# A change to a kernel

A Trainium2 kernel in raw Bass for eight cores. Each change is traced through the code before it is run; then its result is given, and at the end why.

## The inputs

From the reference program:

~~~python
kernel_name = 'mk_seq_preln_d1_jaxref_1024_e91f5b'
~~~

The reference program's inputs, by name, type and shape, before any split over the cores:

~~~text
L0_attn_x: float32 [8, 2048, 1024]
L0_attn_time_decay: float32 [1024]
L0_attn_time_first: float32 [1024]
L0_attn_time_mix_k: float32 [1, 1, 1024]
L0_attn_time_mix_v: float32 [1, 1, 1024]
L0_attn_time_mix_r: float32 [1, 1, 1024]
L0_attn_W_key: float32 [1024, 1024]
L0_attn_W_value: float32 [1024, 1024]
L0_attn_W_receptance: float32 [1024, 1024]
L0_attn_W_output: float32 [1024, 1024]
L0_ffn_router_w: float32 [1024, 16]
L0_ffn_router_bias: float32 [16]
L0_ffn_expert_gate_w: float32 [15, 1024, 512]
L0_ffn_expert_up_w: float32 [15, 1024, 512]
L0_ffn_expert_down_w: float32 [15, 512, 1024]
L0_ffn_conv_w: float32 [512, 1024, 3]
L0_ffn_shared_up_w: float32 [1024, 512]
L0_ffn_shared_down_w: float32 [512, 1024]
~~~

## The kernel

This version passes the check below. Parts that the changes do not touch are left out, as marked.

~~~python
import numpy as np
import concourse.bass as bass
import concourse.mybir as mybir
from concourse.bass_utils import run_bass_kernel_spmd
from contextlib import ExitStack
F32 = mybir.dt.float32
BF16 = mybir.dt.bfloat16
I32 = mybir.dt.int32
U32 = mybir.dt.uint32
AF = mybir.ActivationFunctionType
OP = mybir.AluOpType
AX = mybir.AxisListType
B, T, C = 8, 2048, 1024
CC = 8
NT = T // 128
NCH = 4
NU = NCH * CC
NE = 15
I = 512
ICC = 4
EPS = 1e-5
CAP = 320
NS = NE * CAP
PASSES = -(-T // CAP)
TOKTILES = [(o, min(128, CAP - o)) for o in range(0, CAP, 128)]
NTT = len(TOKTILES)
NCOL = NE * NTT
NTAB = 128 * NCOL
S_LAST = NCH - 1
NW = 4
CASTED = (2, 3, 5, 6, 8, 9, 11, 12, 14)
CAST_UNITS = range(6, 24)
NY = 6
WO_AT = {1: [(0, 0)], 2: [(0, 1)], 3: [(1, 0)], 4: [(1, 1)], 5: [(2, 0), (2, 1)], 6: [(3, 0)], 7: [(3, 1)]}
class Done:
    def __init__(self, sem, ms, px):
        self.sem, self.ms, self.px, self.v = sem, ms, px, 0
    def __call__(self, inst, key=None):
        inst.then_inc(self.sem, 1)
        self.v += 1
        if key is not None:
            self.ms[self.px + ":" + key] = self.v
def stages():
    s = lambda q, ic: (("S", q), ic)
    out = [("ln2", 11), ("g", s(0, 0)), ("T2", 11), ("u", s(0, 0)), ("lg", 2),
           ("g", s(0, 1)), ("wo", 12), ("u", s(0, 1)), ("rk", 2),
           ("g", s(0, 2)), ("wo", 13), ("ln2", 12), ("u", s(0, 2)),
           ("g", s(0, 3)), ("wo", 14), ("ln2", 13), ("T2", 12), ("u", s(0, 3)),
           ("g", s(1, 0)), ("wo", 15), ("ln2", 14), ("T2", 13), ("u", s(1, 0)),
           ("g", s(1, 1)), ("ln2", 15), ("T2", 14), ("u", s(1, 1)), ("sd", 0),
           ("g", s(1, 2)), ("T2", 15), ("sd", 1), ("u", s(1, 2)), ("lg", 3),
           ("g", s(1, 3)), ("sd", 2), ("rk", 3), ("u", s(1, 3)), ("sd", 3),
           ("g", s(2, 0)), ("sd", 4), ("u", s(2, 0)), ("sd", 5),
           ("g", s(2, 1)), ("sd", 6), ("u", s(2, 1)), ("sd", 7),
           ("g", s(2, 2)), ("u", s(2, 2)), ("g", s(2, 3)), ("u", s(2, 3)),
           ("g", s(3, 0)), ("sd", 8), ("u", s(3, 0)), ("sd", 9),
           ("g", s(3, 1)), ("sd", 10), ("u", s(3, 1)), ("sd", 11),
           ("g", s(3, 2)), ("u", s(3, 2)), ("g", s(3, 3)), ("T", 0), ("u", s(3, 3))]
    for e in range(NE):
        for ic in range(ICC):
            out += [("g", (("E", e), ic)), ("u", (("E", e), ic))]
            if e == 0:
                out.append(("sd", 12 + ic))
        if e + 1 < NE:
            out.append(("T", e + 1))
        out.append(("dn", e))
    return out
def build_one(ms, rec):
    nc = bass.Bass("TRN2", target_bir_lowering=False)
    def MS(key):
        return 1 if rec else ms[key]
    def dram(name, shape, dt=F32, kind="ExternalInput"):
        return nc.dram_tensor(name, shape, dt, kind=kind)
# ... lines 74 to 81 left out
    ew_d = dram("ew", [NE, 128, 3 * 4096])
    cw_d = dram("cw", [ICC, 128, 24 * 128])
    su_d = dram("su", [128, ICC * C])
    sd_d = dram("sd", [128, ICC * C])
    rw_d = dram("rw", [128, CC * 16])
    wb_d = dram("wb_d", [len(CASTED), 128, 3 * 4096], BF16, "Internal")
    ln2_d = dram("ln2_d", [T + CAP, C], BF16, "Internal")
    l2T_d = dram("l2T_d", [NCH, 128, CC * 528], BF16, "Internal")
    tab_d = dram("tab_d", [NTAB + 2 * T, 2], F32, "Internal")
# ... lines 91 to 93 left out
    BASE = 16512
    pos = [BASE]
    def place(name, shape, dt, off=None):
        n = int(np.prod(shape[1:])) * (2 if dt == BF16 else 4)
        if off is None:
            off = pos[0]
            pos[0] += -(-n // 32) * 32
        return nc.alloc_sbuf_tensor_at(name, shape, dt, offset=off), off
    wqkv, o_a = place("wqkv", [128, CC, 3, CC, 128], BF16)
    mix0, o_m0 = place("mix0", [128, 3, CC, 512], BF16)
    mix1, o_m1 = place("mix1", [128, 3, CC, 512], BF16)
    mix = [mix0, mix1]
    wo, o_b = place("wo_sb", [128, CC, C], BF16)
# ... lines 107 to 112 left out
    xr1, _ = place("xr1", [128, C], F32)
    xr = [xr0, xr1]
    ln1tok, _ = place("ln1tok", [128, C], BF16)
    x1r0, o_x1 = place("x1r0", [128, C], F32)
    x1r1, _ = place("x1r1", [128, C], F32)
# ... lines 118 to 120 left out
    PQ1, _ = place("PQ1", [128, 2, 516], F32)
    PQ = [PQ0, PQ1]
    EV = [place(f"EV{i}", [128, 2, 512], F32)[0] for i in range(2)]
    DN, _ = place("DN", [128, 2, 512], F32)
    par, _ = place("par_sb", [128, 40], F32)
    cst, _ = place("cst_sb", [128, 80], F32)
    tri, _ = place("tri_sb", [128, 384], BF16)
    rwS, _ = place("rw_sb", [128, CC, 16], BF16)
    ewt, _ = place("ewt", [128, CC], F32)
    eut, _ = place("eut", [128, CC], F32)
    epst, _ = place("epst", [128, 1], F32)
    car, _ = place("car", [128, CC, 2], F32)
# ... lines 133 to 135 left out
    lg, _ = place("lg", [128, 4, 16], F32)
    m8, _ = place("m8", [128, 4, 8], F32)
    i8, _ = place("i8", [128, 4, 8], U32)
    oh, _ = place("oh", [128, 4, 2, 16], F32)
    ohr, _ = place("ohr", [128, 4, 2, 16], F32)
    ohb, _ = place("ohb", [128, 4, 16], BF16)
    dl, _ = place("dl", [128, 4, 20], F32)
    cnt, _ = place("cnt", [128, 16], F32)
    ssum, _ = place("ssum", [128, 4], F32)
    okt, _ = place("okt", [128, NT, 2], F32)
    kpt, _ = place("kpt", [128, NT, 2], F32)
    slt, _ = place("slt", [128, NT, 2], F32)
    ef, _ = place("ef", [128, NT, 2], F32)
    rk, _ = place("rk", [128, NT, 2], F32)
    tks, _ = place("tks", [128, NT, 2, 2], F32)
    rowi, _ = place("rowi", [128, NT, 2], I32)
    w15, _ = place("w15", [128, NT], F32)
    flg, _ = place("flg", [128, 1], F32)
    flg_i, _ = place("flg_i", [128, 1], I32)
    assert pos[0] <= 212863, pos[0]
    w_off = [o_a + 24576, o_m1, o_m0, o_a]
    wt = [place(f"wt{j}", [128, 3 * 4096], BF16, w_off[j])[0] for j in range(NW)]
    cwS = [place(f"cwS{ic}", [128, 24, 128], BF16, o_m0 + 6144 * ic)[0] for ic in range(ICC)]
    suS, _ = place("suS", [128, ICC, CC, 128], BF16, o_a)
    sdS, _ = place("sdS", [128, ICC, C], BF16, o_a + 8192)
    xg = [place(f"xg{j}", [128, NTT, C], BF16, o_b + 6144 * j)[0] for j in range(2)]
    l2r = [place(f"l2r{j}", [128, C], BF16, o_b + 12288 + 2048 * j)[0] for j in range(2)]
    lnS = [place("lnS0", [128, CC, 528], BF16, o_lt)[0], place("lnS1", [128, CC, 528], BF16, o_x)[0]]
    hS = [place(f"hS{j}", [128, ICC, 512], BF16, o_y0 + 4096 * j)[0] for j in range(2)]
    hE = [place(f"hE{j}", [128, ICC, CAP], BF16, o_y1 + 2560 * j)[0] for j in range(2)]
    tabS, _ = place("tabS", [128, NCOL, 2], F32, o_y1 + 5120)
    idxS, _ = place("idxS", [128, NCOL], I32, o_y1 + 5632)
# ... lines 168 to 171 left out
    fbs, _ = place("fbs", [128, CAP], F32, o_m1)
    fby = [place(f"fby{j}", [128, C], F32, o_m1 + 2048 + 4096 * j)[0] for j in range(3)]
    fbl, _ = place("fbl", [128, C], BF16, o_m1 + 14336)
    fbx = [place(f"fbx{j}", [128, C], F32, o_a + 4096 * j)[0] for j in range(3)]
    fidx, _ = place("fidx", [128, 2, NT], I32, o_a + 12288)
    fidx1, _ = place("fidx1", [128, NT], I32, o_a + 12416)
    fwm, _ = place("fwm", [128, NT, 2], F32, o_a + 12480)
    fz, _ = place("fz", [128, C], F32, o_a + 16384)
    TM = lambda b, cc: par[:, 16 + 8 * b + cc:17 + 8 * b + cc]
    IOTA = cst[:, 0:16]
    RB = cst[:, 16:32]
    TOK = cst[:, 32:48]
    DUMP = cst[:, 48:80].rearrange("p (t k) -> p t k", k=2)
    TRI = tri[:, 0:128]
    ONES = tri[:, 128:256]
    EYE = tri[:, 256:384]
# ... lines 188 to 190 left out
    def lns(q):
        return ln2T if q == S_LAST else lnS[q % 2]
    def xsrc(g):
        return x1r[g - 2] if g in (2, 3) else xr[g % 2]
    def w_gu(e, ic, j):
        return wt[e % NW][:, (2 * ic + j) * C:(2 * ic + j + 1) * C].rearrange("p (k o) -> p k o", k=CC)
    def w_dn(e):
        return wt[e % NW][:, 8192:12288].rearrange("p (k o) -> p k o", k=ICC)
    plan = stages()
    gn = {}
    for what, a in plan:
        if what == "g":
            gn[a] = len(gn)
    with ExitStack() as st:
        sem = lambda n: st.enter_context(nc.semaphore(n))
        ps = st.enter_context(nc.psum_tensor("ps", [128, 8, 512], F32))
        pt = [ps[:, 6 + j, :].bitcast(BF16).rearrange("p (k t) -> p k t", k=CC) for j in range(2)]
        s_pe, s_dv, s_sc, s_pl = sem("s_pe"), sem("s_dv"), sem("s_sc"), sem("s_pl")
# ... lines 209 to 217 left out
        s_cw = [sem(f"s_cw{i}") for i in range(ICC)]
        s_su, s_sd = sem("s_su"), sem("s_sd")
        s_wb = [sem(f"s_wb{i}") for i in range(len(CASTED))]
        s_ew = [[sem(f"s_ew{j}_{p}") for p in range(3)] for j in range(NW)]
        s_eb = [[sem(f"s_eb{j}_{p}") for p in range(3)] for j in range(NW)]
        s_ls = [sem(f"s_ls{i}") for i in range(2)]
        s_l2r = [sem(f"s_l2r{i}") for i in range(2)]
        s_t0, s_tb, s_tab, s_z = sem("s_t0"), sem("s_tb"), sem("s_tab"), sem("s_z")
# ... lines 226 to 228 left out
        PE, DV, SC, PL = Done(s_pe, ms, "t"), Done(s_dv, ms, "v"), Done(s_sc, ms, "s"), Done(s_pl, ms, "p")
        def ytile(e, j):
            return e * NTT + j
        def w_here(eng, e, p):
            nth = len([f for f in range(e % NW, e + 1, NW) if (f in CASTED) == (e in CASTED)])
            eng.wait_ge((s_eb if e in CASTED else s_ew)[e % NW][p], 16 * nth)
        def acc_no(what, a):
            return acc_order.index((what, a))
        acc_order = []
        for what, a in plan:
            if what == "sd":
                acc_order.append(("sd", a))
            if what == "dn":
                acc_order += [("dn", ytile(a, j)) for j in range(NTT)]
        def ring_free(eng, n):
            if n >= NY:
                eng.wait_ge(s_acc[n % NY], 16 * (n // NY))
            elif n >= 4:
                eng.wait_ge(s_pe, MS(f"t:u{gn[(('S', 1), ICC - 1)]}"))
        def acc_all(eng, n):
            for r in range(NY):
                k = (n - r + NY - 1) // NY
                if k > 0:
                    eng.wait_ge(s_acc[r], 16 * k)
        main = ExitStack()
        blk = main.enter_context(nc.Block())
        @blk.tensor
        def _(t):
# ... lines 257 to 274 left out
            def turn1(g):
                t.wait_ge(s_sc, MS(f"s:ln1n{g}"))
                if g >= 1:
                    t.wait_ge(s_dv, MS(f"v:l1t{g - 1}"))
                else:
                    t.wait_ge(s_tri, 16)
                for kc in range(CC):
                    mm = t.transpose(pt[0][:, kc, :], ln1tok[:, 128 * kc:128 * (kc + 1)], EYE)
                PE(mm, f"T1_{g}")
            def turn2(g):
                c, i = g // 4, g % 4
                t.wait_ge(s_sc, MS(f"s:ln2n{g}"))
                if g >= 1:
                    t.wait_ge(s_sc, MS(f"s:l2t{g - 1}"))
                for kc in range(CC):
                    mm = t.transpose(pt[1][:, kc, :], ln2tok[g % 2][:, 128 * kc:128 * (kc + 1)], EYE)
                PE(mm, f"T2_{g}")
            def wo_half(g, h):
                c, i = g // 4, g % 4
                if g == 0 and h == 0:
                    t.wait_ge(s_wo, 16)
                if i == 0 and h == 0:
                    t.wait_ge(s_dv, MS(f"v:y{8 * c + 7}"))
                if g >= 1:
                    t.wait_ge(s_dv, MS(f"v:x1_{g - 1}_{h}"))
                for kc in range(CC):
                    mm = t.matmul(ps[:, 4 + h, :], yT[c % 2][:, kc, 128 * i:128 * (i + 1)],
                                  wo[:, kc, 512 * h:512 * (h + 1)], start=(kc == 0), stop=(kc == CC - 1))
                PE(mm, f"wo{g}_{h}")
            def logits(c):
                if c == 0:
                    t.wait_ge(s_rw, 16)
                t.wait_ge(s_sc, MS(f"s:l2t{4 * c + 3}"))
                t.wait_ge(s_dv, MS(f"v:rkf{c - 1}" if c >= 1 else "v:l1t15"))
                for i in range(4):
                    for kc in range(CC):
                        mm = t.matmul(ps[:, 6, 16 * i:16 * (i + 1)], ln2T[:, kc, 16 + 128 * i:144 + 128 * i],
                                      rwS[:, kc, :], start=(kc == 0), stop=(kc == CC - 1))
                PE(mm, f"lg{c}")
            def ranks(c):
                t.wait_ge(s_dv, MS(f"v:oh{c}"))
                for i in range(4):
                    for j in range(i):
                        t.matmul(ps[:, 6, 16 * i:16 * (i + 1)], ONES, ohb[:, j, :], start=(j == 0), stop=False)
                    t.matmul(ps[:, 6, 16 * i:16 * (i + 1)], TRI, ohb[:, i, :], start=(i == 0), stop=True)
                for j in range(4):
                    mm = t.matmul(ps[:, 6, 64:80], ONES, ohb[:, j, :], start=(j == 0), stop=(j == 3))
                PE(mm, f"rk{c}")
            def gate(a):
# ... lines 324 to 332 left out
                if kind == "S":
                    if q == 0:
                        t.wait_ge(s_cw[ic], 16)
                    if ic == 0 and q < S_LAST:
                        t.wait_ge(s_ls[q % 2], 16 * (q // 2 + 1))
# ... lines 338 to 352 left out
            def up(a):
# ... lines 354 to 363 left out
                for kc in range(CC):
# ... lines 365 to 367 left out
                    else:
                        mm = t.matmul(ps[:, pu, 0:CAP], w_gu(q, ic, 1)[:, kc, :], xgT[q % 2][:, kc, :],
                                      start=(kc == 0), stop=(kc == CC - 1))
                PE(mm, f"u{n}")
            def shared_down(g):
                c, i = g // 4, g % 4
                if g == 0:
                    t.wait_ge(s_sd, 16)
                    t.wait_ge(s_dv, MS("v:x1_15_1"))
                else:
                    t.wait_ge(s_dv, MS(f"v:so{g - 1}"))
                t.wait_ge(s_dv, MS(f"v:h{gn[(('S', c), ICC - 1)]}"))
                for h in range(2):
                    for kc in range(ICC):
                        mm = t.matmul(ps[:, 4 + h, :], hS[c % 2][:, kc, 128 * i:128 * (i + 1)],
                                      sdS[:, kc, 512 * h:512 * (h + 1)], start=(kc == 0), stop=(kc == ICC - 1))
                PE(mm, f"sd{g}")
            def turn_rows(e):
                t.wait_ge(s_xg[e % 2], 16 * NTT * (e // 2 + 1))
                for j, (o, w) in enumerate(TOKTILES):
                    q = ytile(e, j)
                    if q == 0:
                        t.wait_ge(s_dv, MS(f"v:rkf{S_LAST}"))
                    elif q == 1:
                        t.wait_ge(s_sc, MS("s:l2t15"))
# ... lines 393 to 399 left out
            def down(e):
                w_here(t, e, 2)
                t.wait_ge(s_dv, MS(f"v:h{gn[(('E', e), ICC - 1)]}"))
                for j, (o, w) in enumerate(TOKTILES):
                    q = ytile(e, j)
                    for h in range(2):
                        if q == 0:
                            t.wait_ge(s_dv, MS("v:so15"))
                        elif h == 0:
                            t.wait_ge(s_sc, MS(f"s:y{q - 1}"))
                        else:
                            t.wait_ge(s_dv, MS(f"v:yo{q - 1}"))
                        for kc in range(ICC):
                            mm = t.matmul(ps[0:w, 4 + h, :], hE[e % 2][:, kc, o:o + w],
                                          w_dn(e)[:, kc, 512 * h:512 * (h + 1)],
# ... lines 415 to 456 left out
        def _(v):
            def settle():
                v.wait_ge(s_dv, DV.v)
            def stats1(g):
                v.wait_ge((s_x if g < 2 else s_x0)[g % 2], 16)
                for h in range(2):
                    DV(v.bn_stats(bns[g % 2][:, h, :], xsrc(g)[:, 512 * h:512 * (h + 1)]))
                settle()
                if g >= 2:
                    v.wait_ge(s_sc, MS(f"s:ln1n{g - 2}"))
                DV(v.bn_aggr(st1[g % 2][:, 6:8], bns[g % 2][:].rearrange("p a b -> p (a b)")), f"st{g}")
            def land1(g):
                c, i = g // 4, g % 4
                if c >= 1 and i == 0:
                    settle()
                    DV(v.tensor_copy(lnT[:, :, 15:16], lnT[:, :, 527:528]))
                v.wait_ge(s_pe, MS(f"t:T1_{g}"))
                DV(v.tensor_copy(lnT[:, :, 16 + 128 * i:144 + 128 * i], pt[0]), f"l1t{g}")
            def diff(s):
                if s >= 2:
                    v.wait_ge(s_pe, MS(f"t:r{8 * (s - 1) - 1}"))
                v.wait_ge(s_dv, MS(f"v:l1t{4 * s + 3}"))
                DV(v.tensor_tensor(mix[s % 2][:, 2], cur, prev, OP.subtract), f"diff{s}")
            def mixmul(s, b):
                settle()
                for cc in range(CC):
                    DV(v.tensor_scalar(mix[s % 2][:, b, cc, :], mix[s % 2][:, 2, cc, :], TM(b, cc), None, OP.mult))
            def mixadd(s, b):
                settle()
                DV(v.tensor_tensor(mix[s % 2][:, b], mix[s % 2][:, b], prev, OP.add), f"x{'kvr'[b]}{s}")
            def y(n):
                s, d = n // CC, n % CC
                if d == 0 and s >= 2:
                    v.wait_ge(s_pe, MS(f"t:wo{4 * (s - 2) + 3}_1"))
                v.wait_ge(s_sc, MS(f"s:rec{n}"))
                DV(v.tensor_tensor(yT[s % 2][:, d, :], DN[:, 0, :], ps[:, 2 + n % 2, :], OP.mult), f"y{n}")
            def wkv(n):
# ... lines 494 to 515 left out
                v.wait_ge(s_sc, MS(f"s:E{n}"))
                v.wait_ge(s_dv, MS(f"v:dn{n}"))
                DV(v.scalar_tensor_tensor(ps[:, 2 + p, :], ps[:, 2 + p, :], 1.0, DN[:, 1, :], OP.add, OP.mult), f"D{n}")
            def x1add(g, h):
                half = slice(512 * h, 512 * (h + 1))
                v.wait_ge(s_pe, MS(f"t:wo{g}_{h}"))
                v.wait_ge(s_x1l[g % 2], 16 * (g // 2 + 1))
                DV(v.tensor_tensor(x1r[g % 2][:, half], x1r[g % 2][:, half], ps[:, 4 + h, :], OP.add), f"x1_{g}_{h}")
            def top2(c):
                gs = slice(4 * c, 4 * c + 4)
                if c == 0:
                    v.wait_ge(s_cst, 16)
                v.wait_ge(s_pe, MS(f"t:lg{c}"))
                DV(v.tensor_tensor(lg[:], ps[:, 6, 0:64].rearrange("p (a b) -> p a b", a=4),
                                   RB.unsqueeze(1).broadcast_to([128, 4, 16]), OP.add), f"lgev{c}")
# ... lines 531 to 548 left out
            def place_rows(c):
                gs = slice(4 * c, 4 * c + 4)
                v.wait_ge(s_pe, MS(f"t:rk{c}"))
                settle()
                DV(v.tensor_tensor(lg[:], ps[:, 6, 0:64].rearrange("p (a b) -> p a b", a=4),
# ... lines 554 to 588 left out
            def hmul(a):
# ... lines 590 to 594 left out
                if kind == "S":
                    if ic == 0:
                        v.wait_ge(s_pe, MS(f"t:sd{4 * (q - 2) + 3}" if q >= 2 else "t:wo11_1"))
                    DV(v.tensor_tensor(hS[q % 2][:, ic, :], sg[n % 2][:], ps[:, pu, :], OP.mult), f"h{n}")
                else:
                    if ic == 0:
                        v.wait_ge(s_pe, MS(f"t:d{ytile(q - 2, NTT - 1)}_1" if q >= 2 else "t:wo15_1"))
                    DV(v.tensor_tensor(hE[q % 2][:, ic, :], sg[n % 2][:, 0:CAP], ps[:, pu, 0:CAP], OP.mult), f"h{n}")
            def shared_out(g):
                n = acc_no("sd", g)
                v.wait_ge(s_pe, MS(f"t:sd{g}"))
                v.wait_ge(s_l2r[g % 2], 16 * (g // 2 + 1))
                ring_free(v, n)
                DV(v.scalar_tensor_tensor(ysb[n % NY][:], l2r[g % 2][:], w15[:, g:g + 1],
                                          ps[:, 4:6, :].rearrange("p a b -> p (a b)"), OP.mult, OP.add), f"so{g}")
            def land_rows(e):
                for j, (o, w) in enumerate(TOKTILES):
                    q = ytile(e, j)
                    if q % 2 == 1:
                        v.wait_ge(s_pe, MS(f"t:T{q}"))
                        DV(v.tensor_copy(xgT[e % 2][:, :, o:o + w], pt[1][:, :, 0:w]), f"xt{q}")
            def yout(e):
                for j, (o, w) in enumerate(TOKTILES):
                    q = ytile(e, j)
                    n = acc_no("dn", q)
                    v.wait_ge(s_pe, MS(f"t:d{q}_1"))
                    ring_free(v, n)
                    DV(v.tensor_scalar(ysb[n % NY][0:w, 512:1024], ps[0:w, 5, :], tabS[0:w, q, 1:2], None, OP.mult),
                       f"yo{q}")
# ... lines 624 to 665 left out
            for what, a in plan:
# ... lines 667 to 678 left out
                        settle()
                        DV(v.tensor_copy(flg_i[:], flg[:]), "flag")
                elif what == "sd":
                    if a == 4:
                        v.wait_ge(s_tab, 16)
                        DV(v.tensor_copy(idxS[:], tabS[:, :, 0]), "idx")
                    shared_out(a)
                elif what == "T":
                    if a == 0:
                        for i in range(2):
                            v.wait_ge(s_x1s[i], 16 * 8)
# ... lines 690 to 695 left out
        def _(s_):
            def ln_stats(src, scr, junk):
                SC(s_.activation(junk, src, AF.Copy, accum_out=scr[:, 0:1]))
                s_.wait_ge(s_sc, SC.v)
                SC(s_.activation(scr[:, 1:2], scr[:, 0:1], AF.Copy, scale=-1.0 / C))
                s_.wait_ge(s_sc, SC.v)
                SC(s_.activation(junk, src, AF.Square, bias=scr[:, 1:2], accum_out=scr[:, 2:3]))
                s_.wait_ge(s_sc, SC.v)
                SC(s_.activation(scr[:, 3:4], scr[:, 2:3], AF.Ln, scale=1.0 / C, bias=epst[:]))
                s_.wait_ge(s_sc, SC.v)
                SC(s_.activation(scr[:, 4:5], scr[:, 3:4], AF.Exp, scale=-0.5))
                s_.wait_ge(s_sc, SC.v)
                SC(s_.activation(scr[:, 5:6], scr[:, 1:2], AF.Copy, scale=scr[:, 4:5]))
            def first1(g):
                scr = st1[g % 2]
                s_.wait_ge(s_dv, MS(f"v:st{g}"))
                SC(s_.activation(scr[:, 3:4], scr[:, 7:8], AF.Ln, bias=epst[:]))
                SC(s_.activation(scr[:, 1:2], scr[:, 6:7], AF.Copy, scale=-1.0))
                s_.wait_ge(s_sc, SC.v - 1)
                SC(s_.activation(scr[:, 4:5], scr[:, 3:4], AF.Exp, scale=-0.5))
                s_.wait_ge(s_sc, SC.v)
                SC(s_.activation(scr[:, 5:6], scr[:, 1:2], AF.Copy, scale=scr[:, 4:5]))
            def stat1(g):
                s_.wait_ge(s_x[g % 2], 16 * ((g - 4) // 2 + 2))
                s_.wait_ge(s_pe, MS(f"t:T1_{g - 1}"))
                ln_stats(xr[g % 2][:], st1[g % 2], ln1tok[:])
            def norm1(g):
                s_.wait_ge(s_sc, SC.v)
                if g >= 1:
                    s_.wait_ge(s_pe, MS(f"t:T1_{g - 1}"))
                SC(s_.activation(ln1tok[:], xsrc(g)[:], AF.Identity, scale=st1[g % 2][:, 4:5], bias=st1[g % 2][:, 5:6]),
                   f"ln1n{g}")
            def stat2(g):
                s_.wait_ge(s_dv, MS(f"v:x1_{g}_1"))
                if g == 0:
                    s_.wait_ge(s_z, 16 * NTT)
                if g >= 2:
                    s_.wait_ge(s_pe, MS(f"t:T2_{g - 2}"))
                    s_.wait_ge(s_l2s[g % 2], 16 * (g // 2))
                ln_stats(x1r[g % 2][:], st2[g % 2], ln2tok[g % 2][:])
            def norm2(g):
                s_.wait_ge(s_sc, SC.v)
                SC(s_.activation(ln2tok[g % 2][:], x1r[g % 2][:], AF.Identity, scale=st2[g % 2][:, 4:5],
                                 bias=st2[g % 2][:, 5:6]), f"ln2n{g}")
            def land2(g):
                c, i = g // 4, g % 4
                if i == 0 and c >= 1:
                    s_.wait_ge(s_l2T, 16 * c)
                    s_.wait_ge(s_pe, MS(f"t:lg{c - 1}"))
                    s_.wait_ge(s_sc, SC.v)
                    SC(s_.activation(ln2T[:, :, 14:16], ln2T[:, :, 526:528], AF.Copy))
                if g == 0:
                    s_.wait_ge(s_dv, MS("v:halo"))
                s_.wait_ge(s_pe, MS(f"t:T2_{g}"))
                SC(s_.activation(ln2T[:, :, 16 + 128 * i:144 + 128 * i], pt[1], AF.Copy), f"l2t{g}")
            def st_ln2(g):
                s_.wait_ge(s_sc, MS(f"s:ln2n{g}"))
                s_.dma_start(ln2_d[128 * g:128 * (g + 1), :], ln2tok[g % 2][:]).then_inc(s_l2s[g % 2], 16)
            def st_l2T(c):
                s_.wait_ge(s_sc, MS(f"s:l2t{4 * c + 3}"))
                s_.dma_start(l2T_d[c], ln2T[:].rearrange("p k t -> p (k t)")).then_inc(s_l2T, 16)
            def ex_k(n):
                if n >= 2:
                    s_.wait_ge(s_dv, MS(f"v:dn{n - 2}"))
                s_.wait_ge(s_pe, MS(f"t:k{n}"))
                SC(s_.activation(EV[n % 2][:, 1, :], ps[:, 0, :], AF.Exp), f"e{n}")
            def ex_r(n):
                s_.wait_ge(s_pe, MS(f"t:r{n}"))
                SC(s_.activation(ps[:, 2 + n % 2, :], ps[:, 2 + n % 2, :], AF.Exp, scale=-1.0), f"E{n}")
            def rec_(n):
                s_.wait_ge(s_dv, MS(f"v:D{n}"))
                SC(s_.activation(ps[:, 2 + n % 2, :], ps[:, 2 + n % 2, :], AF.Ln))
                s_.wait_ge(s_sc, SC.v)
                SC(s_.activation(ps[:, 2 + n % 2, :], ps[:, 2 + n % 2, :], AF.Exp, scale=-1.0), f"rec{n}")
            def rex(c):
                s_.wait_ge(s_dv, MS(f"v:dl{c}"))
                SC(s_.activation(dl[:, :, 0:17], dl[:, :, 0:17], AF.Exp), f"rex{c}")
            def silu(a):
                n = gn[a]
                if n == 0:
                    s_.wait_ge(s_dv, MS("v:y31"))
                s_.wait_ge(s_pe, MS(f"t:g{n}"))
                if n >= 2:
                    s_.wait_ge(s_dv, MS(f"v:h{n - 2}"))
                w = 512 if a[0][0] == "S" else CAP
                SC(s_.activation(sg[n % 2][:, 0:w], ps[:, 2 * (n % 2), 0:w], AF.Silu), f"si{n}")
            def land_rows(e):
                for j, (o, w) in enumerate(TOKTILES):
                    q = ytile(e, j)
                    if q % 2 == 0:
                        s_.wait_ge(s_pe, MS(f"t:T{q}"))
                        SC(s_.activation(xgT[e % 2][:, :, o:o + w], pt[0][:, :, 0:w], AF.Copy), f"xt{q}")
            def yout(e):
                for j, (o, w) in enumerate(TOKTILES):
                    q = ytile(e, j)
                    n = acc_no("dn", q)
                    s_.wait_ge(s_pe, MS(f"t:d{q}_0"))
                    ring_free(s_, n)
                    SC(s_.activation(ysb[n % NY][0:w, 0:512], ps[0:w, 4, :], AF.Copy, scale=tabS[0:w, q, 1:2]), f"y{q}")
# ... lines 795 to 863 left out
        def _(g_):
            pieces = [(k, p) for k in range(len(CASTED)) for p in range(3)]
            def to_bf16(m):
                k, p = pieces[m]
                g_.dma_start(wb_d[k][:, 4096 * p:4096 * (p + 1)], ew_d[CASTED[k]][:, 4096 * p:4096 * (p + 1)]
                             ).then_inc(s_wb[k], 16)
            def carry(n):
                d, p = n % CC, n % 2
                g_.wait_ge(s_dv, MS(f"v:dn{n}"))
                PL(g_.tensor_copy(car[:, d, :].unsqueeze(2), PQ[p][:, :, 512:513]), f"co{n}")
                if CC <= n + 2 < NU:
                    g_.wait_ge(s_pl, MS(f"p:co{n + 2 - CC}"))
                    PL(g_.tensor_copy(PQ[p][:, :, 0:1], car[:, (n + 2) % CC, :].unsqueeze(2)), f"ci{n + 2}")
            def table(c):
                g_.wait_ge(s_dv, MS(f"v:rows{c}"))
                if c == 0:
                    g_.wait_ge(s_t0, 16)
                for g in range(4 * c, 4 * c + 4):
                    for k in range(2):
                        g_.indirect_dma_start(tab_d[:], bass.IndirectOffsetOnAxis(ap=rowi[:, g, k:k + 1], axis=0),
                                              tks[:, g, k, :], None).then_inc(s_tb, 16)
            def expert_w(e):
                if e in CASTED:
                    return
                for p in range(3):
                    if e <= 1:
                        g_.wait_ge(s_pe, MS("t:r31"))
                    elif p < 2:
                        g_.wait_ge(s_pe, MS(f"t:u{gn[(('E', e - NW), 2 * p + 1)]}"))
                    else:
                        g_.wait_ge(s_pe, MS(f"t:d{ytile(e - NW, NTT - 1)}_1"))
                    g_.dma_start(wt[e % NW][:, 4096 * p:4096 * (p + 1)], ew_d[e][:, 4096 * p:4096 * (p + 1)]
                                 ).then_inc(s_ew[e % NW][p], 16)
            def rows_in(e):
                if e == 0:
                    g_.wait_ge(s_dv, MS("v:idx"))
                    g_.wait_ge(s_pe, MS("t:wo15_1"))
                    for i in range(2):
                        g_.wait_ge(s_l2s[i], 16 * 8)
                if e >= 2:
                    g_.wait_ge(s_pe, MS(f"t:T{ytile(e - 2, NTT - 1)}"))
                for j, (o, w) in enumerate(TOKTILES):
                    q = ytile(e, j)
                    g_.indirect_dma_start(xg[e % 2][0:w, j, :], None, ln2_d[:],
                                          bass.IndirectOffsetOnAxis(ap=idxS[0:w, q:q + 1], axis=0)
                                          ).then_inc(s_xg[e % 2], 16)
            def shared_add(g):
                n = acc_no("sd", g)
                if g == 0:
                    for i in range(2):
                        g_.wait_ge(s_x1s[i], 16 * 8)
                g_.wait_ge(s_dv, MS(f"v:so{g}"))
                g_.dma_start(out_d[128 * g:128 * (g + 1), :], ysb[n % NY][:], accum_op=OP.add).then_inc(s_acc[n % NY], 16)
            def rows_add(e):
                acc_all(g_, acc_no("dn", ytile(e, 0)))
                for j, (o, w) in enumerate(TOKTILES):
                    q = ytile(e, j)
                    n = acc_no("dn", q)
                    g_.wait_ge(s_sc, MS(f"s:y{q}"))
                    g_.wait_ge(s_dv, MS(f"v:yo{q}"))
                    g_.indirect_dma_start(out_d[:], bass.IndirectOffsetOnAxis(ap=idxS[0:w, q:q + 1], axis=0),
                                          ysb[n % NY][0:w, :], None, compute_op=OP.add).then_inc(s_acc[n % NY], 16)
            g_.dma_start(tri[:], tri_d[:]).then_inc(s_tri, 16)
            for i in range(2):
# ... lines 928 to 933 left out
            for n in range(NU):
# ... lines 935 to 938 left out
                if n == 5:
                    g_.dma_start(wo[:].rearrange("p k o -> p (k o)"), wo_d[:]).then_inc(s_wo, 16)
                if n in CAST_UNITS:
                    to_bf16(m)
                    m += 1
                if n == 24:
                    g_.wait_ge(s_pe, MS("t:r23"))
                    for ic in range(ICC):
                        g_.dma_start(cwS[ic][:].rearrange("p k o -> p (k o)"), cw_d[ic]).then_inc(s_cw[ic], 16)
                if n == 27:
                    g_.wait_ge(s_pe, MS("t:r26"))
                    g_.dma_start(suS[:].rearrange("p i k o -> p (i k o)"), su_d[:]).then_inc(s_su, 16)
                    g_.dma_start(sdS[:].rearrange("p k o -> p (k o)"), sd_d[:]).then_inc(s_sd, 16)
                if n < NU - CC:
                    carry(n)
                elif n < NU - 2:
                    carry(n)
                if s >= 2 and d == 7:
                    table(s - 2)
            expert_w(0)
            expert_w(1)
            for what, a in plan:
                if what == "rk":
                    table(a)
                elif what == "sd":
                    shared_add(a)
                    if a == 5:
                        rows_in(0)
                        rows_in(1)
                    if m < len(pieces):
                        to_bf16(m)
                        m += 1
                elif what == "T":
                    if a + 2 < NE:
                        rows_in(a + 2)
                elif what == "dn":
                    rows_add(a)
                    if a + NW < NE:
                        expert_w(a + NW)
            acc_all(g_, len(acc_order))
        @blk.sync
        def _(sy):
            def ld_x(g):
                if g in (2, 3):
                    sy.dma_start(x1r[g - 2][:], x_d[128 * g:128 * (g + 1), :]).then_inc(s_x0[g - 2], 16)
                    return
                if g >= 4:
                    sy.wait_ge(s_sc, MS(f"s:ln1n{g - 2 if g >= 6 else g - 4}"))
                sy.dma_start(xr[g % 2][:], x_d[128 * g:128 * (g + 1), :]).then_inc(s_x[g % 2], 16)
            def ld_x1(g):
                if g < 2:
                    sy.wait_ge(s_sc, MS(f"s:ln1n{g + 2}"))
                else:
                    sy.wait_ge(s_x1s[g % 2], 16 * (g // 2))
                    sy.wait_ge(s_sc, MS(f"s:ln2n{g - 2}"))
                sy.dma_start(x1r[g % 2][:], x_d[128 * g:128 * (g + 1), :]).then_inc(s_x1l[g % 2], 16)
            def st_x1(g):
                sy.wait_ge(s_dv, MS(f"v:x1_{g}_1"))
                sy.dma_start(out_d[128 * g:128 * (g + 1), :], x1r[g % 2][:]).then_inc(s_x1s[g % 2], 16)
            def ld_ls(q):
                sy.wait_ge(s_l2T, 16 * (q + 1))
                if q == 0:
                    sy.wait_ge(s_dv, MS("v:xr3"))
                elif q == 1:
                    sy.wait_ge(s_sc, MS("s:ln1n15"))
                    sy.wait_ge(s_pe, MS("t:T1_15"))
                else:
                    sy.wait_ge(s_pe, MS(f"t:u{gn[(('S', q - 2), ICC - 1)]}"))
                sy.dma_start(lnS[q % 2][:].rearrange("p k t -> p (k t)"), l2T_d[q]).then_inc(s_ls[q % 2], 16)
            def ld_l2r(g):
                if g >= 2:
                    sy.wait_ge(s_dv, MS(f"v:so{g - 2}"))
                else:
                    sy.wait_ge(s_pe, MS("t:wo15_1"))
                sy.dma_start(l2r[g % 2][:], ln2_d[128 * g:128 * (g + 1), :]).then_inc(s_l2r[g % 2], 16)
            def expert_w(e):
                if e not in CASTED:
                    return
                sy.wait_ge(s_wb[CASTED.index(e)], 16 * 3)
                for p in range(3):
                    if e < NW:
                        sy.wait_ge(s_pe, MS(f"t:u{gn[(('S', S_LAST), ICC - 1)]}"))
                        if e == 3:
                            sy.wait_ge(s_pe, MS("t:sd15"))
                    elif p < 2:
                        sy.wait_ge(s_pe, MS(f"t:u{gn[(('E', e - NW), 2 * p + 1)]}"))
                    else:
                        sy.wait_ge(s_pe, MS(f"t:d{ytile(e - NW, NTT - 1)}_1"))
                    sy.dma_start(wt[e % NW][:, 4096 * p:4096 * (p + 1)],
                                 wb_d[CASTED.index(e)][:, 4096 * p:4096 * (p + 1)]).then_inc(s_eb[e % NW][p], 16)
            for g in range(4):
                ld_x(g)
            sy.dma_start(par[:], par_d[:]).then_inc(s_par, 16)
# ... lines 1032 to 1073 left out
            ld_ls(2)
            ld_l2r(0)
            ld_l2r(1)
            ld_l2r(2)
            ld_l2r(3)
            ld_l2r(4)
            sy.wait_ge(s_tb, 16 * 2 * NT)
            sy.wait_ge(s_pe, MS("t:wo15_1"))
            sy.dma_start(tabS[:].rearrange("p a c -> p (a c)"),
                         tab_d[0:NTAB, :].rearrange("(p a) c -> p (a c)", p=128)).then_inc(s_tab, 16)
            for g in range(5, NT):
                ld_l2r(g)
            for e in range(2, NE):
                expert_w(e)
        main.close()
        def landed(eng, s_dma, n):
            eng.wait_ge(s_dma, 16 * n)
            if s_dma is s_fg:
                eng.dma_reset(range(s_dma.num, s_dma.num + 1))
            eng.sem_clear(s_dma)
            nc.all_engine_barrier()
# ... lines 1095 to 1115 left out
        with nc.If(most > CAP):
# ... lines 1117 to 1126 left out
            with nc.Fori(0, PASSES - 1):
# ... lines 1128 to 1132 left out
                for g in range(NT):
                    nc.gpsimd.dma_start(fbl[:], ln2_d[128 * g:128 * (g + 1), :]).then_inc(s_fg, 16)
                    landed(nc.gpsimd, s_fg, 1)
                    for k in range(2):
                        rows = fidx[:, 0, g:g + 1] if k == 0 else fidx1[:, g:g + 1]
                        nc.gpsimd.indirect_dma_start(
                            xg_d[:], bass.IndirectOffsetOnAxis(ap=rows, axis=0),
                            fbl[:], None).then_inc(s_fg, 16)
                        landed(nc.gpsimd, s_fg, 1)
                for e in range(NE):
                    nc.gpsimd.dma_start(wt[0][:], ew_d[e]).then_inc(s_fg, 16)
                    nc.sync.dma_start_transpose(xgT[0][:], xg_d[CAP * e:CAP * (e + 1), :]).then_inc(s_fs, 16)
                    landed(nc.sync, s_fs, 1)
# ... lines 1146 to 1187 left out
def build():
    ms = {}
    build_one(ms, True)
    return build_one(ms, False)
# ... lines 1192 to 1229 left out
def kernel(**inputs):
    nc = build()
    in_maps = make_in_maps(inputs)
    res = run_bass_kernel_spmd(nc, in_maps, core_ids=list(range(B)))
    return np.ascontiguousarray(
        np.stack([res.results[b]["out"][0:T] for b in range(B)], axis=0)).astype(np.float32)
~~~

## The check

Each version is built for the chip and then run in the instruction-level simulator with its race detector on. The run must end, and the outputs must be finite and agree with the reference within bounds. A version can fail by a data race, a semaphore race, a deadlock, NaN or inf, wrong values, a read of memory that it has not written, or a refusal by the build. The simulator fills memory that was never written with NaN and refuses most reads of bytes that still belong to an earlier tile.

## Change 1, to the kernel above

~~~diff
--- before.py
+++ after.py
@@ -28,8 +28,9 @@
 NTAB = 128 * NCOL
 S_LAST = NCH - 1
 NW = 4
-CASTED = (2, 3, 5, 6, 8, 9, 11, 12, 14)
-CAST_UNITS = range(6, 24)
+BUF = [0, 1, 0, 1, 0, 1, 0, 1, 0, 1, 2, 0, 3, 1, 2]
+CASTED = (3, 5, 7, 9, 11, 13)
+CAST_UNITS = [n for n in range(6, 24) if n % 3 != 2]
 NY = 6
 WO_AT = {1: [(0, 0)], 2: [(0, 1)], 3: [(1, 0)], 4: [(1, 1)], 5: [(2, 0), (2, 1)], 6: [(3, 0)], 7: [(3, 1)]}
 class Done:
@@ -42,25 +43,24 @@
             self.ms[self.px + ":" + key] = self.v
 def stages():
     s = lambda q, ic: (("S", q), ic)
-    out = [("ln2", 11), ("g", s(0, 0)), ("T2", 11), ("u", s(0, 0)), ("lg", 2),
-           ("g", s(0, 1)), ("wo", 12), ("u", s(0, 1)), ("rk", 2),
-           ("g", s(0, 2)), ("wo", 13), ("ln2", 12), ("u", s(0, 2)),
-           ("g", s(0, 3)), ("wo", 14), ("ln2", 13), ("T2", 12), ("u", s(0, 3)),
-           ("g", s(1, 0)), ("wo", 15), ("ln2", 14), ("T2", 13), ("u", s(1, 0)),
-           ("g", s(1, 1)), ("ln2", 15), ("T2", 14), ("u", s(1, 1)), ("sd", 0),
-           ("g", s(1, 2)), ("T2", 15), ("sd", 1), ("u", s(1, 2)), ("lg", 3),
-           ("g", s(1, 3)), ("sd", 2), ("rk", 3), ("u", s(1, 3)), ("sd", 3),
-           ("g", s(2, 0)), ("sd", 4), ("u", s(2, 0)), ("sd", 5),
-           ("g", s(2, 1)), ("sd", 6), ("u", s(2, 1)), ("sd", 7),
-           ("g", s(2, 2)), ("u", s(2, 2)), ("g", s(2, 3)), ("u", s(2, 3)),
-           ("g", s(3, 0)), ("sd", 8), ("u", s(3, 0)), ("sd", 9),
-           ("g", s(3, 1)), ("sd", 10), ("u", s(3, 1)), ("sd", 11),
-           ("g", s(3, 2)), ("u", s(3, 2)), ("g", s(3, 3)), ("T", 0), ("u", s(3, 3))]
+    out = [("ln2", 11), ("g", s(0, 0)), ("wo", 12), ("T2", 11), ("u", s(0, 0)),
+           ("wo", 13), ("ln2", 12), ("lg", 2), ("g", s(0, 1)), ("ln2", 13), ("T2", 12), ("u", s(0, 1)),
+           ("rk", 2), ("wo", 14), ("T2", 13), ("g", s(0, 2)), ("ln2", 14), ("wo", 15), ("u", s(0, 2)),
+           ("ln2", 15), ("T2", 14), ("g", s(0, 3)), ("T2", 15), ("u", s(0, 3)), ("lg", 3),
+           ("g", s(1, 0)), ("rk", 3), ("u", s(1, 0)), ("sd", 0),
+           ("g", s(1, 1)), ("sd", 1), ("u", s(1, 1)), ("sd", 2), ("idx", 0),
+           ("g", s(1, 2)), ("sd", 3), ("u", s(1, 2)), ("g", s(1, 3)), ("u", s(1, 3)), ("T", 0)]
     for e in range(NE):
         for ic in range(ICC):
             out += [("g", (("E", e), ic)), ("u", (("E", e), ic))]
             if e == 0:
-                out.append(("sd", 12 + ic))
+                out.append(("sd", 4 + ic))
+            if ic == 1 and e in (4, 5):
+                out += [("sd", 2 * e), ("sd", 2 * e + 1)]
+            if ic == 1 and e in (8, 9):
+                out += [("sd", 2 * e - 4), ("sd", 2 * e - 3)]
+        if e < 8:
+            out += [("g", s(2 + e // 4, e % 4)), ("u", s(2 + e // 4, e % 4))]
         if e + 1 < NE:
             out.append(("T", e + 1))
         out.append(("dn", e))
@@ -153,11 +153,11 @@
     flg, _ = place("flg", [128, 1], F32)
     flg_i, _ = place("flg_i", [128, 1], I32)
     assert pos[0] <= 212863, pos[0]
-    w_off = [o_a + 24576, o_m1, o_m0, o_a]
+    w_off = [o_m0, o_m1, o_a, o_a + 24576]
     wt = [place(f"wt{j}", [128, 3 * 4096], BF16, w_off[j])[0] for j in range(NW)]
-    cwS = [place(f"cwS{ic}", [128, 24, 128], BF16, o_m0 + 6144 * ic)[0] for ic in range(ICC)]
-    suS, _ = place("suS", [128, ICC, CC, 128], BF16, o_a)
-    sdS, _ = place("sdS", [128, ICC, C], BF16, o_a + 8192)
+    cwS = [place(f"cwS{ic}", [128, 24, 128], BF16, o_a + 6144 * ic)[0] for ic in range(ICC)]
+    suS, _ = place("suS", [128, ICC, CC, 128], BF16, o_a + 24576)
+    sdS, _ = place("sdS", [128, ICC, C], BF16, o_a + 24576 + 8192)
     xg = [place(f"xg{j}", [128, NTT, C], BF16, o_b + 6144 * j)[0] for j in range(2)]
     l2r = [place(f"l2r{j}", [128, C], BF16, o_b + 12288 + 2048 * j)[0] for j in range(2)]
     lnS = [place("lnS0", [128, CC, 528], BF16, o_lt)[0], place("lnS1", [128, CC, 528], BF16, o_x)[0]]
@@ -193,9 +193,9 @@
     def xsrc(g):
         return x1r[g - 2] if g in (2, 3) else xr[g % 2]
     def w_gu(e, ic, j):
-        return wt[e % NW][:, (2 * ic + j) * C:(2 * ic + j + 1) * C].rearrange("p (k o) -> p k o", k=CC)
+        return wt[BUF[e]][:, (2 * ic + j) * C:(2 * ic + j + 1) * C].rearrange("p (k o) -> p k o", k=CC)
     def w_dn(e):
-        return wt[e % NW][:, 8192:12288].rearrange("p (k o) -> p k o", k=ICC)
+        return wt[BUF[e]][:, 8192:12288].rearrange("p (k o) -> p k o", k=ICC)
     plan = stages()
     gn = {}
     for what, a in plan:
@@ -230,8 +230,33 @@
         def ytile(e, j):
             return e * NTT + j
         def w_here(eng, e, p):
-            nth = len([f for f in range(e % NW, e + 1, NW) if (f in CASTED) == (e in CASTED)])
-            eng.wait_ge((s_eb if e in CASTED else s_ew)[e % NW][p], 16 * nth)
+            nth = len([f for f in range(e + 1) if BUF[f] == BUF[e] and (f in CASTED) == (e in CASTED)])
+            eng.wait_ge((s_eb if e in CASTED else s_ew)[BUF[e]][p], 16 * nth)
+        def w_free(eng, e, p):
+            f = max([f for f in range(e) if BUF[f] == BUF[e]], default=None)
+            if f is None:
+                if BUF[e] < 2:
+                    eng.wait_ge(s_pe, MS("t:r23" if BUF[e] == 0 else "t:r31"))
+                else:
+                    eng.wait_ge(s_pe, MS(f"t:u{gn[(('S', S_LAST), ICC - 1)]}"))
+                    if BUF[e] == 3:
+                        eng.wait_ge(s_pe, MS("t:sd15"))
+            elif p < 2:
+                eng.wait_ge(s_pe, MS(f"t:u{gn[(('E', f), 2 * p + 1)]}"))
+            else:
+                eng.wait_ge(s_pe, MS(f"t:d{ytile(f, NTT - 1)}_1"))
+        def w_next(what, a):
+            if what == "u" and a == (("S", S_LAST), ICC - 1):
+                return [(BUF.index(2), p) for p in range(3)]
+            if what == "sd" and a == NT - 1:
+                return [(BUF.index(3), p) for p in range(3)]
+            if what == "u" and a[0][0] == "E" and a[1] % 2 == 1:
+                e, p = a[0][1], a[1] // 2
+            elif what == "dn":
+                e, p = a, 2
+            else:
+                return []
+            return [(f, p) for f in range(e + 1, NE) if BUF[f] == BUF[e]][0:1]
         def acc_no(what, a):
             return acc_order.index((what, a))
         acc_order = []
@@ -250,6 +275,8 @@
                 k = (n - r + NY - 1) // NY
                 if k > 0:
                     eng.wait_ge(s_acc[r], 16 * k)
+        def acc_rows(eng, n):
+            acc_all(eng, max([m + 1 for m in range(n) if acc_order[m][0] == "dn"], default=0))
         main = ExitStack()
         blk = main.enter_context(nc.Block())
         @blk.tensor
@@ -369,13 +396,22 @@
                         mm = t.matmul(ps[:, pu, 0:CAP], w_gu(q, ic, 1)[:, kc, :], xgT[q % 2][:, kc, :],
                                       start=(kc == 0), stop=(kc == CC - 1))
                 PE(mm, f"u{n}")
+            def bank_read(h, what, a):
+                before, b = acc_order[acc_no(what, a) - 1]
+                if before == "sd":
+                    t.wait_ge(s_dv, MS(f"v:so{b}"))
+                elif h == 0:
+                    t.wait_ge(s_sc, MS(f"s:y{b}"))
+                else:
+                    t.wait_ge(s_dv, MS(f"v:yo{b}"))
             def shared_down(g):
                 c, i = g // 4, g % 4
                 if g == 0:
                     t.wait_ge(s_sd, 16)
                     t.wait_ge(s_dv, MS("v:x1_15_1"))
                 else:
-                    t.wait_ge(s_dv, MS(f"v:so{g - 1}"))
+                    for h in range(2):
+                        bank_read(h, "sd", g)
                 t.wait_ge(s_dv, MS(f"v:h{gn[(('S', c), ICC - 1)]}"))
                 for h in range(2):
                     for kc in range(ICC):
@@ -403,12 +439,7 @@
                 for j, (o, w) in enumerate(TOKTILES):
                     q = ytile(e, j)
                     for h in range(2):
-                        if q == 0:
-                            t.wait_ge(s_dv, MS("v:so15"))
-                        elif h == 0:
-                            t.wait_ge(s_sc, MS(f"s:y{q - 1}"))
-                        else:
-                            t.wait_ge(s_dv, MS(f"v:yo{q - 1}"))
+                        bank_read(h, "dn", q)
                         for kc in range(ICC):
                             mm = t.matmul(ps[0:w, 4 + h, :], hE[e % 2][:, kc, o:o + w],
                                           w_dn(e)[:, kc, 512 * h:512 * (h + 1)],
@@ -679,10 +710,10 @@
                         settle()
                         DV(v.tensor_copy(flg_i[:], flg[:]), "flag")
                 elif what == "sd":
-                    if a == 4:
-                        v.wait_ge(s_tab, 16)
-                        DV(v.tensor_copy(idxS[:], tabS[:, :, 0]), "idx")
                     shared_out(a)
+                elif what == "idx":
+                    v.wait_ge(s_tab, 16)
+                    DV(v.tensor_copy(idxS[:], tabS[:, :, 0]), "idx")
                 elif what == "T":
                     if a == 0:
                         for i in range(2):
@@ -882,18 +913,12 @@
                     for k in range(2):
                         g_.indirect_dma_start(tab_d[:], bass.IndirectOffsetOnAxis(ap=rowi[:, g, k:k + 1], axis=0),
                                               tks[:, g, k, :], None).then_inc(s_tb, 16)
-            def expert_w(e):
+            def expert_w(e, p):
                 if e in CASTED:
                     return
-                for p in range(3):
-                    if e <= 1:
-                        g_.wait_ge(s_pe, MS("t:r31"))
-                    elif p < 2:
-                        g_.wait_ge(s_pe, MS(f"t:u{gn[(('E', e - NW), 2 * p + 1)]}"))
-                    else:
-                        g_.wait_ge(s_pe, MS(f"t:d{ytile(e - NW, NTT - 1)}_1"))
-                    g_.dma_start(wt[e % NW][:, 4096 * p:4096 * (p + 1)], ew_d[e][:, 4096 * p:4096 * (p + 1)]
-                                 ).then_inc(s_ew[e % NW][p], 16)
+                w_free(g_, e, p)
+                g_.dma_start(wt[BUF[e]][:, 4096 * p:4096 * (p + 1)], ew_d[e][:, 4096 * p:4096 * (p + 1)]
+                             ).then_inc(s_ew[BUF[e]][p], 16)
             def rows_in(e):
                 if e == 0:
                     g_.wait_ge(s_dv, MS("v:idx"))
@@ -912,6 +937,7 @@
                 if g == 0:
                     for i in range(2):
                         g_.wait_ge(s_x1s[i], 16 * 8)
+                acc_rows(g_, n)
                 g_.wait_ge(s_dv, MS(f"v:so{g}"))
                 g_.dma_start(out_d[128 * g:128 * (g + 1), :], ysb[n % NY][:], accum_op=OP.add).then_inc(s_acc[n % NY], 16)
             def rows_add(e):
@@ -942,39 +968,43 @@
                     to_bf16(m)
                     m += 1
                 if n == 24:
-                    g_.wait_ge(s_pe, MS("t:r23"))
-                    for ic in range(ICC):
-                        g_.dma_start(cwS[ic][:].rearrange("p k o -> p (k o)"), cw_d[ic]).then_inc(s_cw[ic], 16)
-                if n == 27:
-                    g_.wait_ge(s_pe, MS("t:r26"))
+                    for p in range(3):
+                        expert_w(0, p)
+                if 25 <= n <= 28:
+                    g_.wait_ge(s_pe, MS(f"t:r{n - 1}"))
+                    g_.dma_start(cwS[n - 25][:].rearrange("p k o -> p (k o)"), cw_d[n - 25]).then_inc(s_cw[n - 25], 16)
+                if n == 30:
+                    g_.wait_ge(s_pe, MS("t:r29"))
                     g_.dma_start(suS[:].rearrange("p i k o -> p (i k o)"), su_d[:]).then_inc(s_su, 16)
-                    g_.dma_start(sdS[:].rearrange("p k o -> p (k o)"), sd_d[:]).then_inc(s_sd, 16)
                 if n < NU - CC:
                     carry(n)
                 elif n < NU - 2:
                     carry(n)
                 if s >= 2 and d == 7:
                     table(s - 2)
-            expert_w(0)
-            expert_w(1)
+            g_.wait_ge(s_pe, MS("t:r30"))
+            g_.dma_start(sdS[:].rearrange("p k o -> p (k o)"), sd_d[:]).then_inc(s_sd, 16)
+            for p in range(3):
+                expert_w(1, p)
             for what, a in plan:
                 if what == "rk":
                     table(a)
                 elif what == "sd":
                     shared_add(a)
-                    if a == 5:
-                        rows_in(0)
-                        rows_in(1)
-                    if m < len(pieces):
-                        to_bf16(m)
-                        m += 1
+                elif what == "idx":
+                    rows_in(0)
+                    rows_in(1)
                 elif what == "T":
                     if a + 2 < NE:
                         rows_in(a + 2)
                 elif what == "dn":
                     rows_add(a)
-                    if a + NW < NE:
-                        expert_w(a + NW)
+                elif what == "u" and a[0][0] == "S" and m < len(pieces):
+                    g_.wait_ge(s_pe, MS(f"t:u{gn[a]}"))
+                    to_bf16(m)
+                    m += 1
+                for e, p in w_next(what, a):
+                    expert_w(e, p)
             acc_all(g_, len(acc_order))
         @blk.sync
         def _(sy):
@@ -1011,21 +1041,13 @@
                 else:
                     sy.wait_ge(s_pe, MS("t:wo15_1"))
                 sy.dma_start(l2r[g % 2][:], ln2_d[128 * g:128 * (g + 1), :]).then_inc(s_l2r[g % 2], 16)
-            def expert_w(e):
+            def expert_w(e, p):
                 if e not in CASTED:
                     return
                 sy.wait_ge(s_wb[CASTED.index(e)], 16 * 3)
-                for p in range(3):
-                    if e < NW:
-                        sy.wait_ge(s_pe, MS(f"t:u{gn[(('S', S_LAST), ICC - 1)]}"))
-                        if e == 3:
-                            sy.wait_ge(s_pe, MS("t:sd15"))
-                    elif p < 2:
-                        sy.wait_ge(s_pe, MS(f"t:u{gn[(('E', e - NW), 2 * p + 1)]}"))
-                    else:
-                        sy.wait_ge(s_pe, MS(f"t:d{ytile(e - NW, NTT - 1)}_1"))
-                    sy.dma_start(wt[e % NW][:, 4096 * p:4096 * (p + 1)],
-                                 wb_d[CASTED.index(e)][:, 4096 * p:4096 * (p + 1)]).then_inc(s_eb[e % NW][p], 16)
+                w_free(sy, e, p)
+                sy.dma_start(wt[BUF[e]][:, 4096 * p:4096 * (p + 1)],
+                             wb_d[CASTED.index(e)][:, 4096 * p:4096 * (p + 1)]).then_inc(s_eb[BUF[e]][p], 16)
             for g in range(4):
                 ld_x(g)
             sy.dma_start(par[:], par_d[:]).then_inc(s_par, 16)
@@ -1074,17 +1096,16 @@
             ld_ls(2)
             ld_l2r(0)
             ld_l2r(1)
-            ld_l2r(2)
-            ld_l2r(3)
-            ld_l2r(4)
-            sy.wait_ge(s_tb, 16 * 2 * NT)
-            sy.wait_ge(s_pe, MS("t:wo15_1"))
-            sy.dma_start(tabS[:].rearrange("p a c -> p (a c)"),
-                         tab_d[0:NTAB, :].rearrange("(p a) c -> p (a c)", p=128)).then_inc(s_tab, 16)
-            for g in range(5, NT):
-                ld_l2r(g)
-            for e in range(2, NE):
-                expert_w(e)
+            for what, a in plan:
+                if what == "sd" and a + 2 < NT:
+                    ld_l2r(a + 2)
+                elif what == "idx":
+                    sy.wait_ge(s_tb, 16 * 2 * NT)
+                    sy.wait_ge(s_pe, MS("t:wo15_1"))
+                    sy.dma_start(tabS[:].rearrange("p a c -> p (a c)"),
+                                 tab_d[0:NTAB, :].rearrange("(p a) c -> p (a c)", p=128)).then_inc(s_tab, 16)
+                for e, p in w_next(what, a):
+                    expert_w(e, p)
         main.close()
         def landed(eng, s_dma, n):
             eng.wait_ge(s_dma, 16 * n)
~~~

### Trace

1. Diff in order.
- Constants: `BUF` maps experts to four weight buffers; `CASTED` has 6 entries; `CAST_UNITS` has 12.
- `stages()`: wo/ln2/T2 12..15 move earlier, a new `("idx", 0)` appears, shared chunks 2 and 3 are spread over experts 0..7, and sd 8..15 over experts 4, 5, 8, 9.
- Placement: wt0..3 go to o_m0, o_m1, o_a, o_a+24576; cwS to o_a; suS and sdS to o_a+24576 and o_a+32768.
- `w_gu`, `w_dn`, `w_here` use BUF; `w_free`, `w_next`, `acc_rows`, `bank_read` are new.
- Vector: the idxS copy moves to "idx".
- GpSimd: load points, cast points and waits change.
- Sync: l2r loads, the tabS load and cast weights follow the plan.

2. Does each early load into wqkv land on dead bytes? wqkv is `[128, CC, 3, CC, 128]`, 49152 bytes, 6144 per leading index. The old code freed o_a..+16384 (indices 0..2) with r26, which fits index n%8 per unit. cwS[0] at n=25 waits r24 and covers index 0. cwS[3] at n=28 waits r27, index 3. suS covers 24576..32768, indices 4 and 5, and waits r29. sdS covers 32768..40960, indices 5 and 6, and waits r30. Each range is dead by its wait.

3. wt0 is mix0: 3*8*512*2 = 24576 bytes, last used by chunk 2, units 16..23. `"t:r23"` frees it, and chunk 3 uses mix1, freed by r31 for expert 1. No byte is shared, since o_m0+24576 = o_m1.

4. Can the added GpSimd waits starve `carry`? At n=25 the queue waits r24. Carry 24 was issued before it, and the input for unit 25 came from carry(23). At n=30 r29 is awaited with carry(29) already issued, and units 30 and 31 have no carry of their own. No cycle shows in the printed lines; `unit` and `wkv` are partly left out.

5. Buffer chains: buffer 0 holds 0,2,4,6,8,11; buffer 1 holds 1,3,5,7,9,13; buffer 2 holds 10,14; buffer 3 holds 12. Expert 2 piece 0 waits u(E0,1), piece 1 waits u(E0,3), piece 2 waits the last down of expert 0. Expert 11 takes `s_eb[0]` with nth = 1; expert 13 takes `s_eb[1]` with nth = 5 (3,5,7,9,13); expert 14 takes `s_ew[2]` with nth = 2. `w_next` reaches every expert from 2 on exactly once per piece. Expert 10 overwrites cwS after u(S3,3), in the expert 7 block; expert 12 overwrites suS/sdS after that and sd15. Those are the last readers or come after them.

6. Casts: 12 pieces in the units and 6 more at u(S0,0)..u(S1,1) give 18 = 6*3. Sync waits `16 * 3` on each `s_wb`, the full count for three DMAs, so no partial count can pass.

7. Could sync jam between `ld_l2r` and `expert_w`? It goes sd0, sd1, sd2 (loads 2, 3, 4, waiting so0..so2), then tabS, waiting all table scatters. GpSimd issues table(3) at rk 3, earlier than sd0. Vector reaches idx after so2; so2 needs load 2, which only waits so0. Later, load 10 waits so8 in expert 4, and so8 uses load 8 issued at sd6. The queue advances. l2r rows 12..15 of ln2_d are read only after so10..so13, behind expert work whose `rows_in(0)` waited `s_l2s` at 128, so those stores have landed.

8. The tail of attention: x1add 14 needs ld_x1(14), which waits ln2n12 and st_x1(12); ln2 12 precedes wo 14 in the plan. x1add 15 needs ln2n13, planned after g(S0,1) and before wo 15. stat2(14) waits T2_12 and stat2(15) waits T2_13, both earlier in PE order. land2(12) waits lg2, which PE issues before T2 12. lg3 follows T2 15, and rk2 precedes it for `rkf2`. sd0 waits `v:x1_15_1`. This ordering is acyclic.

9. hS reuse: chunk 2 writes hS[0] from the end of the expert 0 block, after `t:sd3`; chunk 3 writes hS[1] from expert 4, after sd7. sd8..11 sit in experts 4 and 5, after chunk 2 ended in expert 3; sd12..15 in 8 and 9, after chunk 3 ended in 7. lnS[0] for chunk 2 is loaded after u(S0,3) and must now stay alive through expert 3, ln2T through expert 7.

10. Does anything written in that longer span alias lnS0 or ln2T? The printed aliases hS, hE, tabS, idxS, xg and l2r lie at o_y0, o_y1 and o_b. xgT, ysb and sg have their placements left out. Vector's `s_x1s` wait before T 0 suggests xgT replaces x1r, and the ring's wait on u(S1,3) suggests slots 4 and 5 replace lnS1; neither is shown outright. This stays a residual doubt, not a finding.

11. PSUM banks 4 and 5: sd8 follows expert 3's last tile, acc 19. `bank_read` waits s:y11 for bank 4 and v:yo11 for bank 5 before any sd8 matmul. sd9 waits so8; expert 4's first tile waits so9; expert 0's first waits so7. The Trainium skill's PSUM page makes two engines on one bank × quadrant an error, and these waits keep them apart.

12. Accumulates into out_d: the skill's DMA page warns that overlapping accumulates lose an addend. `rows_add(0)` waits accs 0..7. shared_add(8), n=20, calls `acc_rows`, which waits every acc up to 19; shared_add(9) follows with disjoint rows; rows_add(4) waits 22 accs. Might two in-flight DMAs fill one `s_acc` count? Acc n+6 is issued only after so/y/yo, whose `ring_free` awaited acc n in full. For n=20 that is s_acc[2] ≥ 48, covering accs 2, 8, 14. The counts are unambiguous.

13. New name "idx": Vector, GpSimd and sync handle it in printed branches. PE's and ScalarE's plan loops are left out; nothing printed shows them mishandling it. idxS is written before `rows_in(0)` by `MS("v:idx")`, and tabS after wo15_1, so its alias in o_y1 is free. The overflow path's `wt[0]` now lies at o_m0, clear of fbs (o_m1) and fbx (o_a).

14. Weighing: no printed line yields a fault. The riskiest new access is the shared accumulate between expert scatters, closed by `acc_rows(g_, n)`; next is the early write over wqkv, closed by the `t:r{n - 1}` waits. What remains is the hidden placement of xgT and ysb against the longer-lived lnS0 and ln2T. The forecast is a pass.

Verdict before the run: it passes the check (chance of passing: 84 in 100).

### Result

The version passed the check. It also gave the right result on a Trainium2 chip.

## Why change 1 passed

A near version deadlocked:

~~~text
DeadlockException: Deadlock detected!
simulate(): machine quiescent with 5 timeline(s) still parked — deadlock:
  Core 0: PE waits for DVE, DVE waits for PE.
  The program has branches, so an instruction said to be still to come may never run.
  Core 0: PE is stuck at I-2359 (EventSemaphore, just before kernel.py:440): s_dv (Sem101) is 550 and must be >= 638. DVE I-5715 (TensorScalarPtr, kernel.py:649) would add 1, but comes 2 instructions after I-5713, where DVE is stuck; 134 more instructions would add to it.
[cut]
~~~

From that version to this one:

~~~diff
--- before.py
+++ after.py
@@ -397,4 +397,12 @@
                                       start=(kc == 0), stop=(kc == CC - 1))
                 PE(mm, f"u{n}")
+            def bank_read(h, what, a):
+                before, b = acc_order[acc_no(what, a) - 1]
+                if before == "sd":
+                    t.wait_ge(s_dv, MS(f"v:so{b}"))
+                elif h == 0:
+                    t.wait_ge(s_sc, MS(f"s:y{b}"))
+                else:
+                    t.wait_ge(s_dv, MS(f"v:yo{b}"))
             def shared_down(g):
                 c, i = g // 4, g % 4
@@ -403,5 +411,6 @@
                     t.wait_ge(s_dv, MS("v:x1_15_1"))
                 else:
-                    t.wait_ge(s_dv, MS(f"v:so{g - 1}"))
+                    for h in range(2):
+                        bank_read(h, "sd", g)
                 t.wait_ge(s_dv, MS(f"v:h{gn[(('S', c), ICC - 1)]}"))
                 for h in range(2):
@@ -431,10 +440,5 @@
                     q = ytile(e, j)
                     for h in range(2):
-                        if q == 0:
-                            t.wait_ge(s_dv, MS("v:so15"))
-                        elif h == 0:
-                            t.wait_ge(s_sc, MS(f"s:y{q - 1}"))
-                        else:
-                            t.wait_ge(s_dv, MS(f"v:yo{q - 1}"))
+                        bank_read(h, "dn", q)
                         for kc in range(ICC):
                             mm = t.matmul(ps[0:w, 4 + h, :], hE[e % 2][:, kc, o:o + w],
~~~

The plan now interleaves shared-down steps with expert downs, so who last used PSUM banks 4 and 5 can no longer be read off the index. The near version still let `down` wait on `v:so15` when `q == 0`. But `("sd", 15)` stands in expert 9's block, while expert 0's down is the next user of the banks after sd 4..7.

So PE stops before expert 0's first down matmul, waiting for Vector's so15. Vector works through the same plan in order: it can reach so15 only past `yout(0)`, which first waits `t:d0_1`, from the second half of the same tile, which PE has not issued either. That is the message's pair: PE at `s_dv` 550 against 638, Vector parked two instructions before the TensorScalarPtr that would add the next count, the `yo0` multiply. The message does not name keys, but its counts fit: with one increment for each `hmul`, the plan gives Vector 88 increments from `yo0` through `so15`, and 550 + 88 = 638.

`bank_read` replaces the fixed key with `before, b = acc_order[acc_no(what, a) - 1]`. Expert 0's first tile then waits `so7`, sd 8 waits `y11` and `yo11`, and expert 4's first tile waits `so9`. Each is an earlier plan entry, so the wait is reachable, and it names the actual last reader of the banks. The deciding rule comes from the code: each queue runs the plan in order. The bank × quadrant collision rule the wait serves is a skill page's.

The trace in hindsight. Step 11 decided it: it recounted the predecessors (so7, y11/yo11, so9), all correct, though it weighed only the bank conflict and did not ask whether an old fixed key such as so15 could be reached. Step 14 ranked the out_d accumulate as riskiest, and the bank wait was the place a near version broke. The simulator pass settles, for the simulator, step 10's doubt about the hidden placement of xgT and ysb, and the chip run gave right values. Steps 2, 4, 10 and 13 leaned in part on left-out lines (`unit`, the placements, the PE and ScalarE plan loops), as marked there for 4, 10 and 13; step 2 inferred the index n%8 from the old waits.

To carry over. When a plan order shared by several in-order queues is rearranged, recheck every wait whose key was fixed by the old order: it must cover the bank's real last reader, and what it waits for must come earlier in the new plan.
